# A change to a kernel

A Trainium2 kernel in raw Bass. Each change is traced through the code before it is run; then its result is given, and at the end why.

## The inputs

From the reference program:

~~~python
kernel_name = 'mk_decoder_postln_d2_seqx_r4_6eb10c'
~~~

The reference program's inputs, by name, type and shape:

~~~text
x: float32 [8, 256, 256]
ctx_1024: float32 [8, 256, 256]
fside_BxSxS2_0: float32 [8, 256, 256]
mask_BxS2_bf1: bool [8, 256]
mask_BxSxS2_ik1: int32 [8, 256, 256]
L0_attn_W: float32 [768, 256]
L0_attn_b: float32 [768]
L0_xattn_Wq: float32 [256, 256]
L0_xattn_Wk: float32 [256, 256]
L0_xattn_Wv: float32 [256, 256]
L0_xattn_Wo: float32 [256, 256]
L0_xattn_bo: float32 [256]
L0_xattn_g1: float32 [256]
L0_xattn_b1: float32 [256]
L0_xattn_g2: float32 [256]
L0_xattn_b2: float32 [256]
L0_ffn_n1_w: float32 [256]
L0_ffn_n2_w: float32 [256]
L0_ffn_wq: float32 [256, 256]
L0_ffn_wk: float32 [256, 256]
L0_ffn_wv: float32 [256, 256]
L0_ffn_wo: float32 [256, 256]
L0_ffn_qn_w: float32 [16]
L0_ffn_kn_w: float32 [16]
L0_ffn_gate_w: float32 [4, 256]
L0_ffn_e0_up: float32 [512, 256]
L0_ffn_e0_down: float32 [256, 512]
L0_ffn_e1_w1: float32 [512, 256]
L0_ffn_e1_w2: float32 [512, 256]
L0_ffn_e1_down: float32 [256, 512]
L0_ffn_e2_l1: float32 [512, 256]
L0_ffn_e2_l2: float32 [512, 512]
L0_ffn_e2_l3: float32 [512, 512]
L0_ffn_e2_l4: float32 [256, 512]
L0_ffn_e3_down: float32 [256, 256]
L0_ffn_e3_up: float32 [512, 256]
L0_ffn_e3_out: float32 [256, 512]
L1_attn_ln_w: float32 [256]
L1_attn_ln_b: float32 [256]
L1_attn_Wq: float32 [256, 256]
L1_attn_bq: float32 [256]
L1_attn_Wk: float32 [256, 256]
L1_attn_bk: float32 [256]
L1_attn_Wv: float32 [256, 256]
L1_attn_bv: float32 [256]
L1_attn_Wo: float32 [256, 256]
L1_attn_bo: float32 [256]
L1_xattn_wq_k: float32 [256, 256]
L1_xattn_wq_b: float32 [256]
L1_xattn_wk_k: float32 [256, 256]
L1_xattn_wk_b: float32 [256]
L1_xattn_wv_k: float32 [256, 256]
L1_xattn_wv_b: float32 [256]
L1_xattn_wo_k: float32 [256, 256]
L1_xattn_wo_b: float32 [256]
L1_ffn_wg: float32 [256, 8]
L1_ffn_w1: float32 [8, 256, 1024]
L1_ffn_b1: float32 [8, 1024]
L1_ffn_w2: float32 [8, 1024, 256]
L1_ffn_b2: float32 [8, 256]
~~~

## The kernel

This version passes the check below. Parts that the changes do not touch are left out, as marked.

~~~python
from contextlib import ExitStack
import numpy as np
import concourse.bass as bass
from concourse import mybir
F32 = mybir.dt.float32
F32R = mybir.dt.float32r
BF16 = mybir.dt.bfloat16
I32 = mybir.dt.int32
U32 = mybir.dt.uint32
U8 = mybir.dt.uint8
ALU = mybir.AluOpType
ACT = mybir.ActivationFunctionType
AX = mybir.AxisListType
P = 128
B, S, C = 8, 256, 256
H, D = 16, 16
CC = C // P
TT = S // P
PAIRS = H // 2
LAYERS = 5
UNITS = LAYERS * B
RING = 3
MSLOTS, ESLOTS, BANKS = 1, 1, 4
EXPERT_TILES = 8
VSTEP = 17
VROWS = 16 * VSTEP + 16
FFN, CTX = 2, 3
HID = 512
E1, DFF, CAP = 8, 1024, int(1.25 * B * S / 8)
KEEP = 192
SKIP = C - KEEP
Q_PARTS = (0, 0, 1)
K_PARTS = (0, 1, 0)
ROWS = D * len(Q_PARTS)
SHIFT = 2
# ... lines 36 to 41 stand in the diff
    def __call__(self, *label):
        key = self.name, self.known["part"], label
        self.count += self.step
        assert self.known["pass"] or not label or key not in self.known, key
        self.known[key] = self.count
        return self.sem, self.step
    def at(self, *label):
        key = self.name, self.known["part"], label
        assert not self.known["pass"] or key in self.known, key
        return self.sem, self.known.get(key, self.step)
def build(nc, t, known):
    known["part"] = "first"
    outer = ExitStack()
    with outer:
        x5_dram = nc.dram_tensor("x5_rows", [B * S, C], F32, kind="Internal").ap()
        slots_dram = nc.dram_tensor("slot_rows", [E1 * CAP, C], F32, kind="Internal").ap()
        expert_dram = nc.dram_tensor("expert_rows", [E1 * CAP, C], F32, kind="Internal").ap()
        with ExitStack() as ctx:
            attention_layers(nc, outer, ctx, t, known, x5_dram)
# ... lines 61 to 74 stand in the diff
        3: {-20: ["H"], -19: ["T"], -16: ["q"], -14: ["k"], -12: ["swap"], -10: ["xb"], -9: ["split"],
            -6: ["stack"], -4: ["v"]},
        4: {-15: ["masks"], -14: ["keys"], -13: ["T"], -10: ["q"], -9: ["xb"], -8: ["k"],
            -6: ["stack"], -5: ["turn masks"], -3: ["v"], 5: ["group"]},
    }
    AFTER = {8: ["parts", "shift"], 21: ["y0", "y1"], 23: ["yT"], 26: ["w"], 27: ["norm"]}
# ... lines 81 to 85 left out
    for u in range(UNITS):
        l, b = divmod(u, B)
        at = lambda n: PAIRS * u + n
        for where in (BEFORE[l], AFTER):
            for n, steps in where.items():
                for step in steps:
                    if not (l == 2 and step == "norm"):
                        put(at(n), ENDS if step == "parts" else OTHER, step, u, 0)
        if l == 2:
            for n, steps in EXPERT.items():
                for step in steps:
                    put(at(n), OTHER, step, u, 0)
# ... lines 98 to 110 stand in the diff
                    put(at(n), OTHER, "reload", u, kind)
        if u < B - 1:
            put(at(-10), OTHER, "x", u + 1, 0)
        if 2 <= u < 2 + EXPERT_TILES:
            put(at(3), OTHER, "expert weights", u, u - 2)
    order = []
    for at in sorted(slots):
        order += [step for _, step in sorted(slots[at], key=lambda x: x[0])]
    return order
def attention_layers(nc, outer, ctx, t, known, x5_dram):
    def sb(name, shape, dt=F32):
        return ctx.enter_context(nc.sbuf_tensor(name, shape, dt))
    def semaphore(name):
        return outer.enter_context(nc.semaphore(name))
    def signal(name, step=1):
        return Signal(name, semaphore(name), known, step)
    ident = sb("ident", [P, P])
    ident_b = sb("ident_b", [P, P], BF16)
    causal_q = sb("causal_q", [P, P], BF16)
    causal_k = sb("causal_k", [P, P], BF16)
    rope_swap = sb("rope_swap", [P, P])
    head_sum = sb("head_sum", [P, 2 * CC, 2 * H])
    head_spread = sb("head_spread", [2 * H, 2 * CC, P])
    rope_cos = sb("rope_cos", [P, S])
    rope_sin = sb("rope_sin", [P, S])
    sum_cols = sb("sum_cols", [P, 32])
# ... lines 137 to 142 left out
    WEIGHT_OF = {kind: sb(f"weight_{kind}", [P, CC, C]) for kind in "qkvw"}
# ... lines 144 to 155 left out
    HTF = sb("hTf", [P, CC, S])
    KT = [up1b[:, k, :].rearrange("p (c s) -> p c s", c=CC) for k in range(2)]
    QK = sb("qk", [P, 2, CC, S])
    CB = QK[:, 0, :, :]
    MASKS = [QK[:, n, :, :].bitcast(I32) for n in range(2)]
    TMP = sb("tmp", [P, 2, CC, S])
    SP = sb("split", [P, 4, CC * S], F32R)
    QKS = [sb(f"stack{k}", [P, PAIRS, 2, S], F32R) for k in range(RING)]
    V = [sb(f"v{k}", [P, TT, VROWS]) for k in range(RING)]
    PR = sb("probs", [P, 5, 2, TT, S])
    HID_A, HID_B = [sb(f"hidden{k}", [P, 4, S]) for k in range(2)]
    HID_C = PR[:, 4, :, :, :].rearrange("p a b c -> p (a b) c")
    O = sb("o", [P, 4, S])
    Y = sb("y", [P, TT, C])
    YT = sb("yT", [P, CC, S])
    T = [sb(f"t{k}", [P, TT, C]) for k in range(2)]
    NQ = [l2[:, k, 0:S].bitcast(BF16).rearrange("p (a s) -> p a s", a=TT) for k in range(RING)]
    NK = [l2[:, k, S:2 * S].bitcast(BF16).rearrange("p (a s) -> p a s", a=TT) for k in range(RING)]
    GP = [l3[:, k, :].rearrange("p (a s) -> p a s", a=TT) for k in range(2)]
# ... lines 175 to 177 left out
    MV = [sb(f"amv{k}", [P, TT, 2]) for k in range(4)]
    VE = [sb(f"ave{k}", [P, 3, TT]) for k in range(4)]
    RSTD = [sb(f"arstd{k}", [P, 3, TT]) for k in range(4)]
    RATIO = sb("ratio", [P, B, 2, TT])
    MX = sb("mx", [P, TT, 2, PAIRS])
    MB = sb("max_parts", [P, TT, 2, SHIFT, PAIRS])
    MT = sb("mT", [SHIFT * H, S], F32R)
    RS = sb("rs", [P, TT, H])
    NT = TMP[0:2 * H, 0, 0, :]
    GT = sb("gt", [P, 10, TT, 4])
    GM = sb("gmx", [P, 6, TT])
    MSLOT = [ctx.enter_context(nc.psum_tensor(f"mslot{i}", [P, 2, TT, S], F32)) for i in range(MSLOTS)]
    ESLOT = [ctx.enter_context(nc.psum_tensor(f"eslot{i}", [P, 2, TT, S], F32)) for i in range(ESLOTS)]
    BANK = [ctx.enter_context(nc.psum_tensor(f"bank{i}", [P, 2, S], F32)) for i in range(BANKS)]
    bank_filled = signal("bank_filled")
# ... lines 193 to 198 stand in the diff
    maxed = signal("maxed")
    dve_step = signal("dve_step")
    act_step = signal("act_step")
    pool_step = signal("pool_step")
    dve_chain = signal("dve_chain")
    pool_chain = signal("pool_chain")
# ... lines 205 to 211 left out
    stack_in = [[signal(f"stack_in{k}{c}", 16) for c in range(CC)] for k in range(RING)]
    shift_in = [[signal(f"shift_in{k}{a}", 16) for a in range(2)] for k in range(RING)]
# ... lines 214 to 217 left out
    COL = {n: i for i, n in enumerate(
# ... lines 219 to 231 left out
    values = lambda u, kt, h: V[u % RING][:, kt, VSTEP * h:VSTEP * h + 32]
    heads_of = lambda u, tt: V[u % RING][:, tt, 0:VSTEP * H].rearrange("p (h d) -> p h d", d=VSTEP)
    eps_f, eps_n = 1.1920929e-07, 1e-5
    layer = lambda u: u // B
# ... lines 236 to 242 left out
    with nc.Block() as block:
        @block.sync
        def _(sp):
            sp.dma_start(Y[:, 0, 0:P], t["causal_q"]).then_inc(consts_in, 16)
            sp.dma_start(Y[:, 1, 0:P], t["causal_k"]).then_inc(consts_in, 16)
# ... lines 248 to 251 left out
        def _(pool):
# ... lines 253 to 255 left out
            pool.memset(sum_cols[:, 0:D], 0.0)
            pool.memset(sum_cols[:, D:32], 1.0)
            for k in range(RING):
                pool.memset(V[k][:, :, :], 1.0)
        @block.vector
        def _(dve):
            for k in range(RING):
# ... lines 263 to 266 left out
            dve.tensor_copy(ident_b[:, :], ident[:, :])
            dve.tensor_copy(causal_q[:, :], Y[:, 0, 0:P])
            dve.tensor_copy(causal_k[:, :], Y[:, 1, 0:P])
    block = ctx.enter_context(nc.Block())
    ORDER = schedule()
    def bank_of(*label):
        return BANK[known.get(("bank", label), 0)]
    def mixing(u, p):
        if layer(u) == 4 and p % 2 == 0:
            return mixed.at(u, p)
        return bank_filled.at("o", u, p // 2)
    def shift_transfer(u, a):
        first, end = shift_rows(layer(u))
# ... lines 280 to 288 stand in the diff
              "down": dve_read}
    def reader(label):
        kind, u = label[:2]
        if kind == "v":
            return dve_read if layer(u) in VROW else act_read
        if kind in ("q", "k"):
            return act_read if layer(u) in (2, 3) else dve_read
        return READER[kind]
    def last_stack(u):
        return [stack_in[u % RING][c].at(u) for c in range(CC)]
    @block.tensor
# ... lines 300 to 306 stand in the diff
                pe.wait_ge(*reader(last_in_bank[at]).at(*last_in_bank[at]))
            last_in_bank[at] = label
            known["bank", label] = at
            return BANK[at]
        def transposes(label, src):
            ps = bank(*label)
            for c in range(CC):
                for tt in range(TT):
                    mm = pe.transpose(ps[:, c, tt * P:(tt + 1) * P], src[:, tt, c * P:(c + 1) * P], ident[:, :])
            mm.then_inc(*bank_filled(*label))
        def turn(u):
            l, b = divmod(u, B)
            if l == 0:
                pe.wait_ge(*x_in[b].at())
                transposes(("T", u), X[b])
            elif l == 4:
                pe.wait_ge(*pool_step.at("x", u - B))
                transposes(("T", u), X[b])
            else:
                pe.wait_ge(*pool_step.at("h", u))
                transposes(("T", u), HN)
        def source(u):
            l = layer(u)
            if l == 1:
                pe.wait_ge(*act_read.at("TC", u))
# ... lines 332 to 336 left out
        def project(kind, u, src):
            pe.wait_ge(*weight_in[kind].at(layer(u)))
            ps = bank(kind, u)
            for co in range(CC):
                for ci in range(CC):
                    mm = pe.matmul(ps[:, co, :], WEIGHT_OF[kind][:, ci, co * P:(co + 1) * P], src[:, ci, :],
                                   start=ci == 0, stop=ci == CC - 1)
            mm.then_inc(*bank_filled(kind, u))
        def project_rows(kind, u, src):
            pe.wait_ge(*weight_in[kind].at(layer(u)))
            ps = bank(kind, u)
            for tt in range(TT):
                for ci in range(CC):
                    mm = pe.matmul(ps[:, tt, :], src[:, ci, tt * P:(tt + 1) * P], WEIGHT_OF[kind][:, ci, :],
                                   start=ci == 0, stop=ci == CC - 1)
            mm.then_inc(*bank_filled(kind, u))
        def rotary_partners(u):
            for n, kind in enumerate(("q", "k")):
                pe.wait_ge(*act_read.at(kind, u))
                ps = bank(kind + "2", u)
                pe.matmul(ps[:, :, :], rope_swap[:, :], QK[:, n, :, :], start=True, stop=True)\
                    .then_inc(*bank_filled(kind + "2", u))
        def head_sums(u):
            ps = bank("sums", u)
            pe.wait_ge(*act_step.at("sqk", u))
            for n in range(2):
                for c in range(CC):
                    mm = pe.matmul(ps[0:2 * H, 0, :], head_sum[:, n * CC + c, :], TMP[:, n, c, :],
                                   start=n + c == 0, stop=n * CC + c == 2 * CC - 1)
            mm.then_inc(*bank_filled("sums", u))
        def spread_inverses(u):
            pe.wait_ge(*dve_step.at("inverse", u))
            for n, kind in enumerate(("q", "k")):
                ps = bank(kind + "2", u)
# ... lines 371 to 400 stand in the diff
            mm.then_inc(*max_filled(u, p))
        def turn_maxima(u):
            ps = bank("neg", u)
            pe.wait_ge(*dve_step.at("parts", u))
            for qt in range(TT):
                mm = pe.transpose(ps[0:SHIFT * H, 0, qt * P:(qt + 1) * P],
                                  MB[:, qt, :, :, :].rearrange("p a b c -> p (a b c)"), ident[:, :])
            mm.then_inc(*bank_filled("neg", u))
        def scores_for_exp(u, p):
            l = layer(u)
# ... lines 411 to 433 stand in the diff
            mm.then_inc(*exp_filled(u, p))
        def mix_four(u, g):
            l = layer(u)
            if g == 0:
                pe.wait_ge(*reader(("v", u)).at("v", u))
            ps = bank("o", u, g)
            pe.wait_ge(*exped.at(u, 2 * g + 1))
            for kt in range(TT):
                q0 = kt * P if l in CAUSAL else 0
                for j in range(4):
                    mm = pe.matmul(ps[32 * j:32 * j + 32, 0, q0:S], values(u, kt, 4 * g + j),
                                   PR[:, (2 * g + j // 2) % 4, j % 2, kt, q0:S], start=kt == 0, stop=kt == TT - 1)
            mm.then_inc(*bank_filled("o", u, g))
# ... lines 447 to 470 stand in the diff
            ps = bank("y", u, qt)
            for g in range(4):
                mm = pe.transpose(ps[:, g // 2, (g % 2) * P:(g % 2 + 1) * P], O[:, g, qt * P:(qt + 1) * P],
                                  ident[:, :])
            mm.then_inc(*bank_filled("y", u, qt))
        def expert(kind, u, w, src, kc, halves=2):
            for part in range(halves):
                ps = bank(kind, u, part)
                for j in range(2):
                    o = (2 * part + j) * P
                    for k in range(kc):
                        mm = pe.matmul(ps[:, j, :], w[:, k, o:o + P], src[:, k, :], start=k == 0, stop=k == kc - 1)
                mm.then_inc(*bank_filled(kind, u, part))
        def expert_down(u, e, src):
            ps = bank("down", u, e)
            for tt in range(TT):
                for k in range(4):
                    mm = pe.matmul(ps[:, tt, 0:KEEP], src[:, k, tt * P:(tt + 1) * P], downs[:, e, k, :],
                                   start=k == 0, stop=k == 3)
            mm.then_inc(*bank_filled("down", u, e))
        for step, u, n in ORDER:
            l = layer(u)
# ... lines 493 to 499 stand in the diff
                project("q", u, HT[u % 2])
            elif step == "k":
                project("k", u, source(u))
            elif step == "v":
                project_rows("v", u, source(u))
            elif step == "sums":
                head_sums(u)
            elif step == "spread":
# ... lines 508 to 513 stand in the diff
                turn_maxima(u)
            elif step == "exp":
                scores_for_exp(u, n)
            elif step == "mix" and l == 4:
                mix_weighted(u, n)
            elif step == "mix":
# ... lines 520 to 530 left out
            elif step == "Tf":
                pe.wait_ge(*dve_step.at("hf", u))
                transposes(("Tf", u), Y)
            elif step == "gate":
                pe.wait_ge(experts_in, 16 * len(EXPERTS))
                pe.wait_ge(*act_read.at("Tf", u))
                ps = bank("gate", u)
                for tt in range(TT):
                    for ci in range(CC):
                        mm = pe.matmul(ps[:, tt, 0:4], HTF[:, ci, tt * P:(tt + 1) * P], gate[:, ci, :],
                                       start=ci == 0, stop=ci == CC - 1)
                mm.then_inc(*bank_filled("gate", u))
# ... lines 543 to 574 left out
    def _(act):
# ... lines 576 to 586 left out
        def read_projected(kind, u):
            n, l = "qk".index(kind), layer(u)
            act.wait_ge(*bank_filled.at(kind, u))
            ps = bank_of(kind, u)
            bias = (QB, KB)[n].get(l)
            if l in (2, 3) and u > 2 * B:
                act.wait_ge(*dve_step.at("split", u - 1))
# ... lines 594 to 603 left out
            if u >= 1:
                for c in range(CC):
                    act.wait_ge(*stack_in[(u - 1) % RING][c].at(u - 1))
            high = SP[:, 2 * n, :].rearrange("p (c t) -> p c t", c=CC)
            if bias is None:
                a = act.activation(high, ps[:, :, :], ACT.Copy)
            else:
                for c in range(CC):
                    a = act.activation(high[:, c, :], ps[:, c, :], ACT.Identity, bias=col(bias, c))
# ... lines 613 to 622 stand in the diff
            if l in CAUSAL:
                for kt in range(TT):
                    e = act.activation(PR[:, k, :, kt, kt * P:S], ps[:, :, kt, kt * P:S], ACT.Exp, scale=0.25)
            else:
                e = act.activation(PR[:, k, :, :, :].rearrange("p a k q -> p (a k q)"),
                                   ps[:, :, :, :].rearrange("p a k q -> p (a k q)"), ACT.Exp, scale=0.25)
            e.then_inc(*exped(u, p))
        def hidden(kind, u, dst, func, through, halves=2):
            if through is not None:
                act.wait_ge(*through)
            for part in range(halves):
                act.wait_ge(*bank_filled.at(kind, u, part))
                act.activation(dst[:, 2 * part:2 * part + 2, :], bank_of(kind, u, part)[:, :, :], func)\
                   .then_inc(*act_read(kind, u, part))
        free = {k: None for k in range(4)}
        for step, u, n in ORDER:
            l = layer(u)
            if step == "T":
                read_turned("T", u, HT[u % 2], GAIN.get(l))
            elif step == "TC":
                read_turned("TC", u, KT[u % 2], ("g2", "b2"))
            elif step in ("q", "k"):
                read_projected(step, u)
            elif step == "v" and l not in VROW:
                act.wait_ge(*bank_filled.at("v", u))
                for tt in range(TT):
                    a = act.activation(heads_of(u, tt)[:, :, 0:D],
                                       bank_of("v", u)[:, tt, :].rearrange("p (h d) -> p h d", d=D), ACT.Copy)
                a.then_inc(*act_read("v", u))
            elif step == "sums":
                act.wait_ge(*bank_filled.at("sums", u))
                act.activation(NT, bank_of("sums", u)[0:2 * H, 0, :], ACT.Sqrt,
                               bias=eps_col[0:2 * H, :], scale=1.0 / D).then_inc(*act_read("sums", u))
            elif step == "shift":
                if u >= 1:
                    for a in range(2):
                        act.wait_ge(*shift_in[(u - 1) % RING][a].at(u - 1))
                act.wait_ge(*bank_filled.at("neg", u))
                act.activation(MT[:, :], bank_of("neg", u)[0:SHIFT * H, 0, :], ACT.Copy)\
                   .then_inc(*act_read("neg", u))
                act.wait_ge(*act_read.at("neg", u))
# ... lines 664 to 670 stand in the diff
            elif step == "yT" and l > 0:
                read_turned("yT", u, YT, None)
            elif step == "Tf":
                read_turned("Tf", u, HTF, GAIN["f"])
            elif step == "route":
                act.wait_ge(*dve_step.at("gate_sub", u))
# ... lines 677 to 692 left out
    def _(dve):
# ... lines 694 to 696 left out
        def statistics(k, src, label, mean_square):
# ... lines 698 to 706 left out
            a.then_inc(*dve_step("stat", *label))
# ... lines 708 to 721 left out
        def read_values(u):
# ... lines 723 to 726 left out
            if l == 4 and u < 4 * B + RING:
                dve.wait_ge(*pool_step.at("v_zeros", u))
# ... lines 729 to 744 left out
        def split(u):
            l = layer(u)
            full = [QK[:, n, :, :].rearrange("p a b -> p (a b)") for n in range(2)]
            for c in range(CC):
                dve.wait_ge(*stack_in[(u - 1) % RING][c].at(u - 1))
            for n, kind in enumerate("qk"):
                dve.wait_ge(*dve_read.at(kind + "2", u))
                if l == 3:
                    dve.wait_ge(*pool_step.at("cos" + kind, u))
                    then(dve.tensor_tensor(QK[:, n, :, :], QK[:, n, :, :], TMP[:, n, :, :], ALU.add))
                dve.tensor_copy(SP[:, 2 * n, :], full[n]).then_inc(*dve_step("high " + kind, u))
            for n, kind in enumerate("qk"):
                dve.wait_ge(*dve_step.at("high " + kind, u))
                a = dve.tensor_tensor(SP[:, 2 * n + 1, :], full[n], SP[:, 2 * n, :], ALU.subtract)
            a.then_inc(*dve_step("split", u))
        def maximum(u, p):
            l = layer(u)
            if p == 0 and u >= 1:
                dve.wait_ge(*dve_step.at("parts", u - 1))
# ... lines 764 to 770 left out
            a.then_inc(*maxed(u, p))
        def maxima_parts(u):
            m = MX[:, :, :, :].rearrange("p q a h -> p (q a) h")
            high, low = [MB[:, :, :, j, :].rearrange("p q a h -> p (q a) h") for j in range(2)]
            dve.wait_ge(*maxed.at(u, PAIRS - 1))
            then(dve.tensor_scalar(high.bitcast(F32R), m, -1.0, None, ALU.mult))
            dve.scalar_tensor_tensor(out=low.bitcast(F32R), in0=m, scalar=-1.0, in1=high, op0=ALU.mult, op1=ALU.subtract)\
               .then_inc(*dve_step("parts", u))
        def outputs(u, qt):
            dve.wait_ge(*bank_filled.at("y", u, qt))
# ... lines 781 to 783 left out
            dve.tensor_tensor(dst, ps[:, :, 0:D], RS[:, qt, :].unsqueeze(2).to_broadcast([P, H, D]), ALU.mult)\
               .then_inc(*dve_read("y", u, qt))
        def residual(u):
            l, b = divmod(u, B)
            t_, x_ = T[u % 2][:, :, :], X[b][:, :, :]
            if u >= 2:
                dve.wait_ge(*pool_step.at("x", u - 2))
# ... lines 791 to 800 left out
            else:
                dve.wait_ge(*pool_step.at("xb", u))
                dve.tensor_tensor(t_, ps[:, :, :], x_, ALU.add).then_inc(*dve_read("w", u))
            dve.wait_ge(*dve_read.at("w", u))
        def routing(u):
# ... lines 806 to 822 left out
            then(dve.tensor_reduce(m(4), g(1), AX.X, ALU.add))
            then(dve.reciprocal(m(4), m(4)))
            then(dve.tensor_tensor(g(8), g(1), wide(4), ALU.mult))
            then(dve.tensor_tensor(g(8), g(8), g(7), ALU.mult))
            then(dve.tensor_reduce(m(5), g(8), AX.X, ALU.add))
            then(dve.tensor_scalar(m(5), m(5), 1e-8, None, ALU.add))
            then(dve.reciprocal(m(5), m(5)))
            then(dve.tensor_tensor(g(9), g(8), wide(5), ALU.mult))
        def read_gate(u):
            dve.wait_ge(*bank_filled.at("gate", u))
            dve.tensor_scalar(GT[:, 2, :, :], bank_of("gate", u)[:, :, 0:4], 3.4028235e38, -3.4028235e38,
# ... lines 834 to 836 left out
            dve.tensor_tensor(GT[:, 0, :, :], GT[:, 2, :, :],
                              GM[:, 0, :].unsqueeze(2).to_broadcast([P, TT, 4]), ALU.subtract)\
               .then_inc(*dve_step("gate_sub", u))
        def add_expert(u, e):
            dve.wait_ge(*bank_filled.at("down", u, e))
            ps = bank_of("down", u, e)
            for tt in range(TT):
                acc = T[u % 2][:, tt, SKIP:C]
                a = dve.scalar_tensor_tensor(out=acc, in0=ps[:, tt, 0:KEEP], scalar=GT[:, 9, tt, e:e + 1], in1=acc,
                                             op0=ALU.mult, op1=ALU.add)
            a.then_inc(*dve_read("down", u, e))
# ... lines 848 to 861 stand in the diff
                read_values(u)
            elif step == "sums":
                dve.wait_ge(*act_read.at("sums", u))
                dve.reciprocal(NT, NT).then_inc(*dve_step("inverse", u))
            elif step == "spread":
                normalise_heads(u)
# ... lines 868 to 870 left out
                split(u)
            elif step == "max":
                maximum(u, n)
            elif step == "parts":
                maxima_parts(u)
            elif step == "weight":
# ... lines 877 to 883 stand in the diff
            elif step == "y1":
                outputs(u, 1)
            elif step == "w":
                residual(u)
                statistics(u % 2, T[u % 2], (u,), l == 2)
            elif step == "scaled":
                dve.wait_ge(*pool_step.at("rstd", u))
                for tt in range(TT):
                    a = dve.tensor_scalar(Y[:, tt, :], T[u % 2][:, tt, :], RSTD[u % 2][:, 0, tt:tt + 1], None, ALU.mult)
                a.then_inc(*dve_step("hf", u))
                dve.wait_ge(*dve_step.at("hf", u))
                then(dve.tensor_tensor(T[u % 2][:, :, :], T[u % 2][:, :, :], X[b][:, :, :], ALU.add))
# ... lines 896 to 899 left out
            elif step == "e1b":
                for part in range(2):
# ... lines 902 to 904 left out
                    dve.tensor_tensor(hid, bank_of("e1b", u, part)[:, :, :], hid, ALU.mult)\
# ... lines 906 to 911 left out
    def _(pool):
# ... lines 913 to 915 left out
        def inverse_roots(k, label, eps, again=None):
            pool.wait_ge(*dve_step.at("stat", *label))
            a = pool.tensor_scalar(VE[k][:, 0, :], MV[k][:, :, 1], eps, None, ALU.add)
            n = 1
            if again is not None:
                pool.tensor_scalar(VE[k][:, 1, :], MV[k][:, :, 1], 1.0 + again, eps * again, ALU.mult, ALU.add)
                a = pool.tensor_scalar(VE[k][:, 2, :], MV[k][:, :, 1], eps, None, ALU.add)
                n = 3
            then(a)
            pool.tensor_tensor(RSTD[k][:, 0:n, :], VE[k][:, 0:n, :], powers[:, 0:n, :], ALU.pow)\
                .then_inc(*pool_step("rstd", *label))
        def centred(k, u, label, again):
            b = u % B
            pool.wait_ge(*pool_step.at("rstd", *label))
            if again:
                pool.tensor_copy(RATIO[:, b, :, :], RSTD[k][:, 1:3, :])
            for tt in range(TT):
                a = pool.tensor_scalar(X[b][:, tt, :], T[u % 2][:, tt, :], MV[k][:, tt, 0:1], RSTD[k][:, 0, tt:tt + 1],
                                       ALU.subtract, ALU.mult)
# ... lines 935 to 942 stand in the diff
                    for c in range(CC):
                        pool.wait_ge(*stack_in[(u - 1) % RING][c].at(u - 1))
                pool.tensor_scalar(m_row[:, :], mr_u8[:, :], -LOW, LOW, ALU.mult, ALU.add)\
                    .then_inc(*pool_step("m_row", u))
            elif step == "H":
                pool.wait_ge(*pool_step.at("x", u - B))
                if u > B:
                    pool.wait_ge(*bank_filled.at("T", u - 1))
                for tt in range(TT):
                    a = pool.tensor_scalar(HN[:, tt, :], X[b][:, tt, :], RATIO[:, b, 0, tt:tt + 1],
                                           RATIO[:, b, 1, tt:tt + 1], ALU.mult, ALU.mult)
                a.then_inc(*pool_step("h", u))
            elif step == "swap":
                for k, kind in enumerate(("q", "k")):
                    pool.wait_ge(*bank_filled.at(kind + "2", u))
                    qk = QK[:, k, :, :]
                    pool.tensor_tensor(qk, qk, rope_cos[:, :].unsqueeze(1).to_broadcast([P, CC, S]), ALU.mult)\
                        .then_inc(*pool_step("cos" + kind, u))
            elif step == "xb":
                if l == 4:
                    pool.wait_ge(*bank_filled.at("T", u))
                else:
                    pool.wait_ge(*pool_step.at("h", u))
                x_ = X[b][:, :, :]
                if l == 3:
                    then(pool.tensor_tensor(x_, x_, x_, ALU.add))
                pool.wait_ge(*row_in[1].at(l))
                b_ = rows[:, 1, :].unsqueeze(1).to_broadcast([P, TT, C])
                pool.tensor_tensor(x_, x_, b_, ALU.add).then_inc(*pool_step("xb", u))
            elif step == "turn masks":
                pool.wait_ge(*mask_in.at(u, 1))
                for dst, src in ((NQ, MASKS[0]), (NK, MASKS[1])):
                    a = pool.tensor_scalar(dst[u % RING], src, 4.0e9, -4.0e9, ALU.mult, ALU.add)
                a.then_inc(*pool_step("nk", u))
                if u < 4 * B + RING:
                    pool.wait_ge(*bank_filled.at("o", u - RING, PAIRS // 2 - 1))
                    for tt in range(TT):
                        a = pool.memset(heads_of(u, tt)[:, :, D:VSTEP], 0.0)
                    a.then_inc(*pool_step("v_zeros", u))
            elif step == "weight":
# ... lines 983 to 989 stand in the diff
                    inverse_roots(u % 2, (u,), eps_f)
                else:
                    inverse_roots(u % 2, (u,), eps_n, {0: eps_n, 1: eps_f}.get(l))
            elif step == "norm":
                centred(u % 2, u, (u,), l in (0, 1))
            elif step == "normf":
# ... lines 996 to 998 left out
    def _(sp):
        flat = "b p t c -> (b p) t c"
        def stack(u):
            l, k = layer(u), u % RING
            if u >= RING:
                sp.wait_ge(*exp_filled.at(u - RING, PAIRS - 1))
            for j, (a, b) in enumerate(zip(Q_PARTS, K_PARTS)):
                if j == 0 and l in (2, 3):
                    sp.wait_ge(*dve_step.at("high q", u))
                    sp.wait_ge(*dve_step.at("high k", u))
# ... lines 1009 to 1011 left out
                elif j == 1 and l in (2, 3):
                    sp.wait_ge(*dve_step.at("split", u))
# ... lines 1014 to 1025 left out
            for c in range(CC):
                ones = QKS[k][HALF * (c + 1) - 1:HALF * (c + 1), :, 1, :].bitcast(F32)
                row = slice(HALF * c + ROWS, HALF * c + ROWS + 1)
                if l == 1:
                    if u < B + RING:
                        sp.dma_start(QKS[k][row, :, 0, :].bitcast(F32), ones).then_inc(*stack_in[k][c]())
                    sp.wait_ge(*pool_step.at("m_row", u))
# ... lines 1033 to 1047 left out
        for step, u, n in ORDER:
# ... lines 1049 to 1051 left out
            elif step == "context":
                if u > B:
                    sp.wait_ge(*bank_filled.at("TC", u - 1))
                sp.dma_start(CB, t["ctx"][b:b + 1].rearrange(flat)).then_inc(*ctx_in(u))
            elif step == "mask":
                if u > B:
                    sp.wait_ge(*pool_step.at("m_row", u - 1))
                sp.dma_start(mr_u8[:, :], t["m_rows"][b:b + 1].rearrange("b o t -> (b o) t")).then_inc(*m_in(u))
            elif step == "masks":
                if u == 4 * B:
                    sp.wait_ge(*dve_step.at("split", u - 1))
                else:
                    sp.wait_ge(*pool_step.at("nk", u - 1))
                sp.dma_start(MASKS[0], t["mask"][b:b + 1].rearrange(flat)).then_inc(*mask_in(u, 0))
# ... lines 1066 to 1072 left out
            elif step == "group":
                if u >= 4 * B + 2:
                    sp.wait_ge(*dve_step.at("weighted", u - 2, PAIRS - 1))
                    sp.wait_ge(*pool_step.at("weighted", u - 2, PAIRS - 1))
                sp.dma_start(GP[u % 2], t["gpT"][b:b + 1].rearrange(flat)).then_inc(*group_in[u % 2](u))
            elif step == "stack":
                stack(u)
            elif step == "shift":
                sp.wait_ge(*act_read.at("neg", u))
                sp.dma_start(*shift_transfer(u, 1)).then_inc(*shift_in[u % RING][1](u))
# ... lines 1083 to 1088 left out
            elif step == "xb" and b == B - 1 and l in (1, 3):
                sp.wait_ge(*pool_step.at("xb", u))
# ... lines 1091 to 1095 left out
            elif step == "out":
                sp.wait_ge(*pool_step.at("x", u))
# ... lines 1098 to 1104 left out
def routed_mixture(nc, ctx, t, known, x5_dram, slots_dram, expert_dram):
    def sb(name, shape, dt=F32):
        return ctx.enter_context(nc.sbuf_tensor(name, shape, dt))
    def signal(name, step=1):
        return Signal(name, ctx.enter_context(nc.semaphore(name)), known, step)
    G = B * S // P
# ... lines 1111 to 1148 left out
    rstd = sb("rstd2", [P, G])
    half = sb("neg_half2", [P, G])
    BANK = [ctx.enter_context(nc.psum_tensor(f"pbank{i}", [P, 512], F32)) for i in range(8)]
# ... lines 1152 to 1182 left out
    UPS = [BANK[k] for k in range(2, 5)]
    DOWNS = [BANK[k] for k in range(5, 8)]
# ... lines 1185 to 1214 left out
    TURN = [BANK[k] for k in (0, 1, 5, 6)]
    def logits(pe, n):
        pe.wait_ge(*turned_by(n).at(n))
        for k in range(2):
            g = 2 * n + k
            for ci in range(CC):
                mm = pe.matmul(BANK[2][:, g * E1:(g + 1) * E1], xt[:, n % 4, ci, k * P:(k + 1) * P], wg[:, ci, :],
                               start=ci == 0, stop=ci == CC - 1)
        mm.then_inc(*pe_logits(n))
# ... lines 1224 to 1226 left out
    def _(pe):
        pe.wait_ge(*const_in.at("b2"))
        for n in range(G // 2):
# ... lines 1230 to 1232 left out
            for c in range(CC):
                for k in range(2):
                    mm = pe.transpose(TURN[n % 4][:, (2 * c + k) * P:(2 * c + k + 1) * P],
                                      x5[:, 2 * n + k, c * P:(c + 1) * P], ident[:, :])
            mm.then_inc(*pe_turned(n))
# ... lines 1238 to 1245 left out
        for n in range(ST // 2):
# ... lines 1247 to 1250 left out
            for c in range(CC):
                for k in range(2):
                    mm = pe.transpose(TURN[n % 4][:, (2 * c + k) * P:(2 * c + k + 1) * P],
                                      rows[:, 2 * n + k, c * P:(c + 1) * P], ident[:, :])
            mm.then_inc(*pe_rows(n))
# ... lines 1256 to 1260 left out
        for e in range(E1):
# ... lines 1262 to 1264 left out
            for f in range(FC):
                if ups >= 3:
                    pe.wait_ge(*act_up.at(*divmod(ups - 3, FC)))
# ... lines 1268 to 1270 left out
                for ci in range(CC):
                    mm = products(UPS[ups % 3][:, 0:CAP], (w1_high[:, ci, fs], w1_low[:, ci, fs]),
                                  (xs_high[:, ci, at], xs_low[:, ci, at]), ci == 0, ci == CC - 1)
                mm.then_inc(*pe_up(e, f))
# ... lines 1275 to 1278 left out
            for j, (c0, m) in enumerate(CH):
                if e >= 1:
                    pe.wait_ge(*dve_down.at(e - 1, j))
                for f in range(FC):
                    if j == 0:
                        pe.wait_ge(*dve_hid.at(e, f))
                    mm = products(DOWNS[j][0:m, 0:C], (hid_high[e % 2][:, f, c0:c0 + m],
                                                      hid_low[e % 2][:, f, c0:c0 + m]),
                                  (w2_high[:, f, :], w2_low[:, f, :]), f == 0, f == FC - 1)
                mm.then_inc(*pe_down(e, j))
    @block.scalar
    def _(act):
# ... lines 1291 to 1310 left out
        for e in range(E1):
            for f in range(FC):
# ... lines 1313 to 1315 left out
                if e * FC + f >= 3:
                    act.wait_ge(*dve_hid.at(*divmod(e * FC + f - 3, FC)))
# ... lines 1318 to 1325 left out
    def _(dve):
# ... lines 1327 to 1347 left out
        dve.tensor_tensor(L(0), L(2), wide(0), ALU.subtract).then_inc(*dve_done("sub"))
# ... lines 1349 to 1376 left out
        def weights_low(name, e):
            low, high, full = {"w1": (w1_low, w1_high, w1), "w2": (w2_low, w2_high, w2)}[name]
            dve.wait_ge(*act_high.at(name, e))
            dve.tensor_tensor(low[:, :, :], full[:, :, :], high[:, :, :], ALU.subtract).then_inc(*dve_low(name, e))
        weights_low("w1", 0)
        weights_low("w2", 0)
        for n in range(ST // 2):
            dve.wait_ge(*act_rows.at(n))
            at = slice(2 * n * P, (2 * n + 2) * P)
            dve.tensor_tensor(xs_low[:, :, at], TURN[n % 4][:, :].rearrange("p (a b) -> p a b", a=CC),
                              xs_high[:, :, at], ALU.subtract).then_inc(*dve_rows(n))
        for e in range(E1):
            for f in range(FC):
                dve.wait_ge(*act_up.at(e, f))
                dve.tensor_tensor(hid_low[e % 2][:, f, :], hid[:, (e * FC + f) % 3, :], hid_high[e % 2][:, f, :],
                                  ALU.subtract).then_inc(*dve_hid(e, f))
# ... lines 1393 to 1402 left out
        def normalised(k):
            dve.wait_ge(*pool_done.at("rstd", k))
# ... lines 1405 to 1425 left out
    def _(pool):
# ... lines 1427 to 1443 left out
        for k in range(4):
# ... lines 1445 to 1449 left out
            pool.tensor_tensor(rstd[:, four], ve[:, four], half[:, four], ALU.pow).then_inc(*pool_done("rstd", k))
# ... lines 1451 to 1486 left out
    out["mask"] = ahead(tiles(m))
# ... lines 1488 to 1522 left out
def kernel(**inputs):
# ... lines 1524 to 1526 left out
    known = {"pass": False}
# ... lines 1528 to 1532 left out
~~~

## The check

Each version is built for the chip and then run in the instruction-level simulator with its race detector on. The run must end, and the outputs must be finite and agree with the reference within bounds. A version can fail by a data race, a semaphore race, a deadlock, NaN or inf, wrong values, a read of memory that it has not written, or a refusal by the build. The simulator fills memory that was never written with NaN and refuses most reads of bytes that still belong to an earlier tile. The race detector takes semaphore waits and drains, with what follows from them, as order. Queue order serves between TensorE's matmuls and transposes, except in the row-tile case below; on another engine it does not order a compute instruction's write after an earlier compute instruction's read, whatever the distance. It also counts as data races, when nothing orders them, two engines on one PSUM bank and 32-partition quadrant, reads included; two matmuls from different row tiles of one tiling mode into one bank and quadrant; and two Pool instructions in which different Q7 cores both read or both write the same 16 partitions, the cores being counted from each operand's start partition. A wait on an engine's compute instruction covers its earlier compute instructions. Most reads of SBUF or PSUM bytes last written under another tensor's name are refused, padding included.

## Change 1, to the kernel above

~~~diff
--- before.py
+++ after.py
@@ -36,6 +36,7 @@
 HALF = P // 2
 LOW = -1.0e30
 CAUSAL = (0, 2)
+MASKED = (0, 2, 4)
 class Signal:
     def __init__(self, name, sem, known, step=1):
         self.name, self.sem, self.known, self.step, self.count = name, sem, known, step, 0
@@ -61,14 +62,14 @@
         known["part"] = "routed"
         with ExitStack() as ctx:
             routed_mixture(nc, ctx, t, known, x5_dram, slots_dram, expert_dram)
-ENDS, EXP, MAX, WEIGHT, OTHER, MIX = range(6)
+ENDS, MASK, EXP, MAX, WEIGHT, OTHER, MIX = range(7)
 def schedule():
     slots = {}
     def put(at, rank, *step):
         slots.setdefault(at, []).append((rank, step))
     BEFORE = {
         0: {-13: ["T"], -10: ["q"], -8: ["k"], -6: ["stack"], -4: ["v"]},
-        1: {-17: ["context"], -14: ["centre"], -13: ["H"], -12: ["T"], -11: ["TC"], -10: ["q", "mask"], -9: ["xb"],
+        1: {-17: ["context"], -14: ["context sums"], -13: ["H", "centre"], -12: ["T"], -11: ["TC"], -10: ["q", "mask"], -9: ["xb"],
             -8: ["k"], -6: ["mask row", "stack"], -4: ["v"]},
         2: {-20: ["H"], -19: ["T"], -16: ["q"], -14: ["k"], -13: ["sums"], -11: ["spread"], -9: ["split"],
             -6: ["stack"], -4: ["v"]},
@@ -98,13 +99,18 @@
         if l == 4:
             put(at(28), OTHER, "out", u, 0)
         for p in range(PAIRS):
+            if l in MASKED:
+                put(at(p), MASK, "max mask", u, p)
+                put(at(11 + p), MASK, "exp mask", u, p)
             put(at(p), MAX, "max", u, p)
             put(at(11 + p), EXP, "exp", u, p)
             if l == 4:
                 put(at(11 + p), WEIGHT, "weight", u, p)
-                put(at(13 + p), MIX, "mix", u, p)
+                put(at(12 + p), MIX, "mix", u, p)
             elif p % 2 == 1:
                 put(at(12 + p), MIX, "mix", u, p)
+        if l == 4:
+            put(at(12 + PAIRS), MIX, "mix", u, PAIRS)
         if b == B - 1 and l + 1 < LAYERS:
             for kind, n in LAST[l].items():
                 if (l, kind) != (0, "w"):
@@ -193,6 +199,7 @@
     max_filled = signal("max_filled")
     exp_filled = signal("exp_filled")
     mixed = signal("mixed")
+    summed = signal("summed")
     act_read = signal("act_read")
     dve_read = signal("dve_read")
     exped = signal("exped")
@@ -280,9 +287,9 @@
         return (QKS[u % RING][HALF * a + first:HALF * a + end, :, 0, :].bitcast(F32),
                 MT[a * SHIFT * PAIRS:(a + 1) * SHIFT * PAIRS, :].bitcast(F32))
     def weighted_free(u, p):
-        if p >= 2:
-            return mixing(u, p - 2)
-        return mixing(u - 1, PAIRS - 2 + p) if layer(u - 1) == 4 else mixing(u - 1, PAIRS - 1)
+        if p >= 3:
+            return mixing(u, p - 3)
+        return mixing(u - 1, (6, 7, 5)[p] if layer(u - 1) == 4 else PAIRS - 1)
     READER = {"T": act_read, "TC": act_read, "neg": act_read, "sums": act_read, "q2": dve_read, "k2": dve_read, "o": act_read,
               "y": dve_read, "yT": act_read, "w": dve_read, "Tf": act_read, "gate": dve_read, "e0": act_read, "e1a": act_read,
               "e1b": dve_read, "e2a": act_read, "e2b": act_read, "e2c": act_read, "e3a": act_read, "e3b": act_read,
@@ -300,7 +307,10 @@
     def _(pe):
         last_in_bank = [None] * BANKS
         turn_of = {"bank": 0}
+        filling = set()
         def bank(*label):
+            while turn_of["bank"] % BANKS in filling:
+                turn_of["bank"] += 1
             at = turn_of["bank"] % BANKS
             turn_of["bank"] += 1
             if last_in_bank[at] is not None:
@@ -371,30 +381,50 @@
                 for c in range(CC):
                     mm = pe.matmul(ps[:, c, :], head_spread[:, n * CC + c, :], NT, start=True, stop=True)
                 mm.then_inc(*bank_filled(kind + "2", u))
+        def slot_for_max(u, p):
+            n = PAIRS * u + p
+            if n >= MSLOTS:
+                pe.wait_ge(*maxed.at(*divmod(n - MSLOTS, PAIRS)))
+        def slot_for_exp(u, p):
+            n = PAIRS * u + p
+            if n >= ESLOTS:
+                pe.wait_ge(*exped.at(*divmod(n - ESLOTS, PAIRS)))
+        def mask_for_max(u, p):
+            l = layer(u)
+            if l == 4 and p == 0:
+                pe.wait_ge(*pool_step.at("nk", u))
+            slot_for_max(u, p)
+            ps = MSLOT[(PAIRS * u + p) % MSLOTS]
+            for a in range(2):
+                if l == 4:
+                    pe.matmul(ps[:, a, :, :], ident_b[:, :], NQ[u % RING][:, :, :], start=True, stop=False)
+                else:
+                    for qt in range(TT):
+                        pe.matmul(ps[:, a, qt, qt * P:(qt + 1) * P], ident_b[:, :], causal_q[:, :],
+                                  start=qt == 0, stop=False, skip_group_check=True)
+        def mask_for_exp(u, p):
+            l = layer(u)
+            slot_for_exp(u, p)
+            ps = ESLOT[(PAIRS * u + p) % ESLOTS]
+            for a in range(2):
+                if l == 4:
+                    pe.matmul(ps[:, a, :, :], ident_b[:, :], NK[u % RING][:, :, :], start=True, stop=False)
+                else:
+                    for kt in range(TT):
+                        pe.matmul(ps[:, a, kt, kt * P:(kt + 1) * P], ident_b[:, :], causal_k[:, :],
+                                  start=kt == 0, stop=False, skip_group_check=True)
         def scores_for_max(u, p):
             l = layer(u)
             if p == 0:
                 for c in range(CC):
                     pe.wait_ge(*stack_in[u % RING][c].at(u))
-                if l == 4:
-                    pe.wait_ge(*pool_step.at("nk", u))
-            n = PAIRS * u + p
-            if n >= MSLOTS:
-                pe.wait_ge(*maxed.at(*divmod(n - MSLOTS, PAIRS)))
-            ps = MSLOT[n % MSLOTS]
-            heads = (2 * p, 2 * p + 1)
+            if l not in MASKED:
+                slot_for_max(u, p)
+            ps = MSLOT[(PAIRS * u + p) % MSLOTS]
             k = shift_rows(l)[0]
-            if l in CAUSAL:
-                for a in range(2):
-                    for qt in range(TT):
-                        pe.matmul(ps[:, a, qt, qt * P:(qt + 1) * P], ident_b[:, :], causal_q[:, :],
-                                  start=qt == 0, stop=False, skip_group_check=True)
-            elif l == 4:
-                for a in range(2):
-                    pe.matmul(ps[:, a, :, :], ident_b[:, :], NQ[u % RING][:, :, :], start=True, stop=False)
             for qt in range(TT):
                 m = (qt + 1) * P if l in CAUSAL else S
-                for a, h in enumerate(heads):
+                for a, h in enumerate((2 * p, 2 * p + 1)):
                     mm = pe.matmul(ps[:, a, qt, 0:m], queries(u, h, k)[:, qt * P:(qt + 1) * P],
                                    keys(u, h, k)[:, 0:m], start=l in (1, 3), stop=l in (1, 3) or qt == TT - 1,
                                    skip_group_check=l in CAUSAL)
@@ -411,23 +441,13 @@
             if p == 0:
                 pe.wait_ge(*shift_in[u % RING][0].at(u))
                 pe.wait_ge(*shift_in[u % RING][1].at(u))
-            n = PAIRS * u + p
-            if n >= ESLOTS:
-                pe.wait_ge(*exped.at(*divmod(n - ESLOTS, PAIRS)))
-            ps = ESLOT[n % ESLOTS]
-            heads = (2 * p, 2 * p + 1)
+            if l not in MASKED:
+                slot_for_exp(u, p)
+            ps = ESLOT[(PAIRS * u + p) % ESLOTS]
             k = shift_rows(l)[1]
-            if l in CAUSAL:
-                for a in range(2):
-                    for kt in range(TT):
-                        pe.matmul(ps[:, a, kt, kt * P:(kt + 1) * P], ident_b[:, :], causal_k[:, :],
-                                  start=kt == 0, stop=False, skip_group_check=True)
-            elif l == 4:
-                for a in range(2):
-                    pe.matmul(ps[:, a, :, :], ident_b[:, :], NK[u % RING][:, :, :], start=True, stop=False)
             for kt in range(TT):
                 q0 = kt * P if l in CAUSAL else 0
-                for a, h in enumerate(heads):
+                for a, h in enumerate((2 * p, 2 * p + 1)):
                     mm = pe.matmul(ps[:, a, kt, q0:S], keys(u, h, k)[:, kt * P:(kt + 1) * P],
                                    queries(u, h, k)[:, q0:S], start=l in (1, 3), stop=l in (1, 3) or kt == TT - 1,
                                    skip_group_check=l in CAUSAL)
@@ -447,24 +467,30 @@
         def mix_weighted(u, p):
             if p == 0:
                 pe.wait_ge(*reader(("v", u)).at("v", u))
-            if p % 2 == 0:
-                bank("o", u, p // 2)
-            ps = bank_of("o", u, p // 2)
-            pe.wait_ge(*exped.at(u, p))
-            rows_of = [32 * (2 * (p % 2) + a) for a in range(2)]
+            if p < PAIRS:
+                if p % 2 == 0:
+                    bank("o", u, p // 2)
+                    filling.add(known["bank", ("o", u, p // 2)])
+                pe.wait_ge(*exped.at(u, p))
+            if p > 0:
+                pe.wait_ge(*dve_step.at("weighted", u, p - 1))
+                pe.wait_ge(*pool_step.at("weighted", u, p - 1))
             for kt in range(TT):
-                for a, r in enumerate(rows_of):
-                    pe.matmul(ps[r:r + 32, 0, :], sum_cols[:, :], PR[:, p % 3, a, kt, :], start=kt == 0, stop=False)
-            pe.wait_ge(*dve_step.at("weighted", u, p))
-            pe.wait_ge(*pool_step.at("weighted", u, p))
-            for kt in range(TT):
-                for a, r in enumerate(rows_of):
-                    mm = pe.matmul(ps[r:r + 32, 0, :], values(u, kt, 2 * p + a), PR[:, 3 + p % 2, a, kt, :],
-                                   start=False, stop=kt == TT - 1)
-            if p % 2 == 0:
-                mm.then_inc(*mixed(u, p))
-            else:
-                mm.then_inc(*bank_filled("o", u, p // 2))
+                for a in range(2):
+                    if p < PAIRS:
+                        r = 32 * (2 * (p % 2) + a)
+                        sums = pe.matmul(bank_of("o", u, p // 2)[r:r + 32, 0, :], sum_cols[:, :],
+                                         PR[:, p % 2, a, kt, :], start=kt == 0, stop=False)
+                    if p > 0:
+                        r = 32 * (2 * ((p - 1) % 2) + a)
+                        mm = pe.matmul(bank_of("o", u, (p - 1) // 2)[r:r + 32, 0, :], values(u, kt, 2 * p - 2 + a),
+                                       PR[:, 2 + (p - 1) % 3, a, kt, :], start=False, stop=kt == TT - 1)
+            if p > 0:
+                mm.then_inc(*(bank_filled("o", u, (p - 1) // 2) if p % 2 == 0 else mixed(u, p - 1)))
+            if p > 0 and p % 2 == 0:
+                filling.remove(known["bank", ("o", u, (p - 1) // 2)])
+            if p < PAIRS:
+                sums.then_inc(*summed(u, p))
         def turn_outputs(u, qt):
             if qt == 0:
                 pe.wait_ge(*act_read.at("o", u, PAIRS // 2 - 1))
@@ -493,7 +519,7 @@
             if step == "T":
                 turn(u)
             elif step == "TC":
-                pe.wait_ge(*dve_step.at("hc", u))
+                pe.wait_ge(*pool_step.at("hc", u))
                 transposes(("TC", u), CB)
             elif step == "q":
                 pe.wait_ge(*act_read.at("T", u))
@@ -508,6 +534,10 @@
                 spread_inverses(u)
             elif step == "swap":
                 rotary_partners(u)
+            elif step == "max mask":
+                mask_for_max(u, n)
+            elif step == "exp mask":
+                mask_for_exp(u, n)
             elif step == "max":
                 scores_for_max(u, n)
             elif step == "shift":
@@ -613,10 +643,14 @@
             a.then_inc(*act_read(kind, u))
         def exponentials(u, p):
             l = layer(u)
-            k = p % 3 if l == 4 else p % 4
+            k = p % 2 if l == 4 else p % 4
             if free[k] is not None:
-                act.wait_ge(*mixing(*free[k]))
-            free[k] = (u, p)
+                for through in free[k]:
+                    act.wait_ge(*through)
+            if l == 4:
+                free[k] = [summed.at(u, p), dve_step.at("weighted", u, p), pool_step.at("weighted", u, p)]
+            else:
+                free[k] = [mixing(u, p)]
             n = PAIRS * u + p
             act.wait_ge(*exp_filled.at(u, p))
             ps = ESLOT[n % ESLOTS]
@@ -664,7 +698,8 @@
                 act.dma_start(*shift_transfer(u, 0)).then_inc(*shift_in[u % RING][0](u))
             elif step == "exp":
                 exponentials(u, n)
-            elif step == "mix" and n % 2 == 1:
+            elif step == "mix" and (n % 2 == 1 if l < 4 else n in (2, 4, 6, 8)):
+                n = n if l < 4 else n - 1
                 act.wait_ge(*bank_filled.at("o", u, n // 2))
                 act.activation(O[:, n // 2, :], bank_of("o", u, n // 2)[:, 0, :], ACT.Copy)\
                    .then_inc(*act_read("o", u, n // 2))
@@ -848,14 +883,11 @@
             dve.wait_ge(*dve_read.at("down", u, e))
         for step, u, n in ORDER:
             l, b = divmod(u, B)
-            if step == "centre":
+            if step == "context sums":
                 dve.wait_ge(*ctx_in.at(u))
+                if u > B:
+                    dve.wait_ge(*pool_step.at("hc", u - 1))
                 statistics(CTX, CB, ("c", u), False)
-                dve.wait_ge(*pool_step.at("rstd", "c", u))
-                for tt in range(TT):
-                    a = dve.tensor_scalar(CB[:, tt, :], CB[:, tt, :], MV[CTX][:, tt, 0:1], RSTD[CTX][:, 0, tt:tt + 1],
-                                          ALU.subtract, ALU.mult)
-                a.then_inc(*dve_step("hc", u))
             elif step in ("q", "k") and l in (0, 1, 4):
                 low_part(step, u)
             elif step == "v" and l in VROW:
@@ -877,7 +909,7 @@
                 dve.wait_ge(*exped.at(u, n))
                 dve.wait_ge(*group_in[u % 2].at(u))
                 dve.wait_ge(*weighted_free(u, n))
-                dve.tensor_tensor(PR[:, 3 + n % 2, 0, :, :], PR[:, n % 3, 0, :, :], GP[u % 2], ALU.mult)\
+                dve.tensor_tensor(PR[:, 2 + n % 3, 0, :, :], PR[:, n % 2, 0, :, :], GP[u % 2], ALU.mult)\
                    .then_inc(*dve_step("weighted", u, n))
             elif step == "y0":
                 outputs(u, 0)
@@ -935,8 +967,14 @@
             a.then_inc(*pool_step("x", u))
         for step, u, n in ORDER:
             l, b = divmod(u, B)
-            if step == "centre":
+            if step == "context sums":
                 inverse_roots(CTX, ("c", u), eps_n)
+            elif step == "centre":
+                pool.wait_ge(*pool_step.at("rstd", "c", u))
+                for tt in range(TT):
+                    a = pool.tensor_scalar(CB[:, tt, :], CB[:, tt, :], MV[CTX][:, tt, 0:1], RSTD[CTX][:, 0, tt:tt + 1],
+                                           ALU.subtract, ALU.mult)
+                a.then_inc(*pool_step("hc", u))
             elif step == "mask row":
                 pool.wait_ge(*m_in.at(u))
                 if u > B:
@@ -983,7 +1021,7 @@
                 pool.wait_ge(*exped.at(u, n))
                 pool.wait_ge(*group_in[u % 2].at(u))
                 pool.wait_ge(*weighted_free(u, n))
-                pool.tensor_tensor(PR[:, 3 + n % 2, 1, :, :], PR[:, n % 3, 1, :, :], GP[u % 2], ALU.mult)\
+                pool.tensor_tensor(PR[:, 2 + n % 3, 1, :, :], PR[:, n % 2, 1, :, :], GP[u % 2], ALU.mult)\
                     .then_inc(*pool_step("weighted", u, n))
             elif step == "w":
                 if l == 2:
~~~

### Trace

1. Hunks, in diff order.
- `MASKED = (0, 2, 4)`; new rank `MASK` between `ENDS` and `EXP`.
- Layer 1 "centre" splits into "context sums" (-14) and "centre" (-13, after "H").
- New "max mask"/"exp mask" steps. Layer 4 "mix" moves from 13+p to 12+p, with a ninth step p=8 at 20.
- New signal `summed`; `weighted_free` gets depth 3.
- `bank()` skips banks in `filling`.
- Mask matmuls move out of the score functions (MSLOT, ESLOT).
- `mix_weighted` does the sums of p and the products of p-1.
- TC waits on Pool's "hc".
- ACT: `k = p % 2`, `free` holds lists, and O is read at n in (2,4,6,8).
- DVE/Pool: weighted tiles go to `PR[:, 2 + n % 3]`; Pool does the centring of CB.

2. Masks for max. `mask_for_max(u,p)` calls `slot_for_max`, which waits `maxed` of n-1 (MSLOTS=1). For u=16, p=0 that is maxed(15,7), so the DVE read of both banks is over. The step ranks before "exp" in the slot. Can PE stick there? max(u,p-1) lies one slot earlier on both engines, and (u,0) needs max(u-1,7) at slot 8u-1. It closes. Layers 1 and 3 keep the wait through `if l not in MASKED`.

3. Accumulation. MSLOT is [P,2,2,256] fp32, one 2 KiB bank per `a`. Between mask and scores only ESLOT matmuls can be issued, which touch other banks, so no `first_mm` clears these bits. Per the Trainium skill's PSUM page, a start clears its own bank and written quadrants only. Causal start is `qt==0`, as before the move.

4. NQ/NK. The `nk` wait moved to "max mask" p=0, the first NQ read. exp mask(u,0) comes 11 slots later on the same PE queue, so it is covered. Could Pool's turn masks(u) overwrite NK[u%3] while exp mask(u-3,7) reads it? Pool's weight(u-3,7) at slot 8u-6 waits `exped(u-3,7)`, which implies exp_filled and the earlier mask matmul; turn masks sits at 8u-5. Closed.

5. `mix_weighted` by hand.
- p=0: bank o0 enters `filling`; waits exped(u,0); sums to rows 0 and 32; `summed(u,0)`.
- p=1: waits exped(u,1) and weighted(u,0) of both engines; sums to rows 64 and 96, products of pair 0 to rows 0 and 32 from PR[2]. Same bank, different quadrants, so the start at kt=0 leaves pair 0's bits set. `mixed(u,0)`.
- p=2: o1 opens in another bank, since o0 is still in `filling`; products of pair 1 finish o0 from PR[3]; `bank_filled("o",u,0)`; o0 is removed.
- p=7: sums of 7, products of 6 from PR[2], `mixed(u,6)`.
- p=8: products of 7 from PR[3], values 14+a, `bank_filled("o",u,3)`; no sums, no `summed`.
In both kinds the signalled instruction is the last of its kind. All operands have K=128, so no row tiles differ.

6. PR slots 0 and 1. ACT exp(u,p) overwrites PR[p%2], read by the sums of p-2 and by DVE and Pool weight(p-2). `free[k]` lists exactly summed, DVE weighted and Pool weighted. Positions: exp at 11+p, sums of p-2 at 10+p, weight at 9+p; all earlier. At u=32, p=0 the entry is mixing(31,4), the last layer 3 user of PR[0]; p=1 gets mixing(31,5). For the next u, free[0] is (u,6). Closed.

7. PR slots 2 to 4. Weight p writes 2+p%3. For p>=3 it waits mixing(u,p-3), signalled at mix step p-2, slot 10+p. Across units the last users of residues 0, 1, 2 are 6, 7, 5, matching `(6, 7, 5)[p]`. For u=32, mixing(31,7) covers every layer 3 use of PR[2..3], and earlier expert reads of PR[4].

8. Cycle through the new edge? weight(u+1,0) sits at 8u+19 with rank WEIGHT and waits mixed(u,6), made by mix(u,7) at 8u+19, rank MIX: later in ORDER. Before it PE has exp(u+1,0), max(u+2,3), the masks of these two, and T(u+4). None needs a DVE or Pool step after weight(u+1,0): maxed(u+2,2) is a slot earlier, T waits Pool x(u-4) and a bank reader from earlier slots. mix(u,7) itself needs weighted(u,6), slot 17. Likewise weight(u+1,1) at slot 20 waits mix(u,8) at slot 20, which needs weighted(u,7) from slot 18. weight(u+1,2) waits mixing(u,5), slot 18. No cycle.

9. Banks. Between steps at most one bank is in `filling`; a second joins only inside an even step. At 8u+12, mix(u-1,8) was put before mix(u,0), so o(u-1,3) is released first; if its bank is next, `act_read("o",u-1,3)` comes from ACT's step n=8, before anything ACT does later. At 8u+13, y0, y1 and v use the other three. A wrap onto an open bank is prevented by the `while`. Consumers use `bank_of` with labels recorded by PE, so the rotation stays consistent between builds.

10. O. ACT writes O[:,0] of u after bank_filled("o",u,0) at slot 8u+14. The transposes y0/y1 of u-1 read O at 8u+13, earlier on PE, so covered. y0(u) at 21 waits act_read("o",u,3), made at 20.

11. Context. DVE reads CB after `ctx_in`; Pool computes rstd after `stat`, then waits its own rstd and writes CB in place; PE waits Pool "hc". SP's next load waits bank_filled TC(u-1). Is MV[3] overwritten while Pool reads it? DVE now waits `pool_step.at("hc", u - 1)` for u > B. RSTD[3] and VE[3] are Pool writes after Pool reads, which queue order does not cover; Pool waits stat("c",u), which follows DVE's wait on hc(u-1). Ordered. The Pool instruction has the form of `centred`: SBUF only, partition 0 start.

12. Removed DVE wait. DVE no longer waits rstd("c",u). Could `statistics` scratch need it? Those lines are left out; where the next "w" is one of layer 1, its statistics follows `dve.wait_ge(*dve_read.at("w", u))`, a wait on a later DVE instruction, which covers the earlier read. The pair w(u-5) then context at slot 8u-14 is adjacent before and after alike, with no ordering wait taken away between them. CB to layer 2: ACT's q(16) write waits bank_filled q(16), after TC(15) on PE.

13. Weighing. No memory is added and no fault was found. The riskiest access is the weighted write to PR[2..4] at a unit boundary, closed by `(6, 7, 5)[p]`, with the same-slot wait shown acyclic in step 8. What remains is unseen code that might name the old "hc" or depend on DVE's dropped wait. The forecast is that the version passes.

Verdict before the run: it passes the check (chance of passing: 85 in 100).

### Result

The version passed the check. It also gave the right result on a Trainium2 chip.

## Why change 1 passed

A near version failed with a data race:

~~~text
RaceCondition: Single-core race (core 0)
WRITE(probs) without proper synchronization with prior op READ(probs) which is PE instruction #6458, but this WRITE is only synchronized with PE instructions through #6446.
Prior Instruction I-8521 :  PE Matmult out=[dt.float32@bank2_set+16384:[[512, 32], [1, 256]]] in=[dt.float32@probs_set+2560:[[5120, 128], [1, 256]], dt.float32@v2_set+221:[[576, 128], [1, 32]]] start_tensor_calc=False stop_tensor_calc=False tile_size=(128, 32) tile_position=(0, 32) 
[cut]
~~~

From that version to this one:

~~~diff
--- before.py
+++ after.py
@@ -290,5 +290,5 @@
         if p >= 3:
             return mixing(u, p - 3)
-        return mixing(u - 1, PAIRS - 3 + p) if layer(u - 1) == 4 else mixing(u - 1, PAIRS - 1)
+        return mixing(u - 1, (6, 7, 5)[p] if layer(u - 1) == 4 else PAIRS - 1)
     READER = {"T": act_read, "TC": act_read, "neg": act_read, "sums": act_read, "q2": dve_read, "k2": dve_read, "o": act_read,
               "y": dve_read, "yT": act_read, "w": dve_read, "Tf": act_read, "gate": dve_read, "e0": act_read, "e1a": act_read,
~~~

The easiest place to break was the reuse of the weighted tiles `PR[:, 2 + n % 3]` at a unit boundary. In one unit, the last pairs in tiles 2, 3 and 4 are 6, 7 and 5. `(6, 7, 5)[p]` makes DVE and Pool wait for exactly those products.

The near version had `PAIRS - 3 + p`, which gives 5, 6, 7. Pair 0 of the next unit then waited only for pair 5 while overwriting the tile of pair 6. Pair 1 waited for 6 while overwriting the tile of 7. Only pair 2 waited long enough.

The message fits the first case. `probs_set+2560` is 2·1024 + 512, so tile 2, second head. `v2_set+221` is 17·13, so head 13 of pair 6. The late read is PE #6458, and the write is ordered only through #6446. The writer is cut off; it is likely Pool's product for pair 0, since Pool writes the second head.

`exped` of pair 0 does not help: its scores rank `EXP`, before the `MIX` step in the same slot that reads pair 6's products.

The deciding rule comes from the check and the message: a write needs a wait that reaches the last read. The tile rotation comes from the code.

The trace in hindsight. The forecast was right. Step 7 decided it: residues 0, 1 and 2 end with pairs 6, 7 and 5, matching the line whose near form raced. Step 5 recounts correctly: pair 6 is read from PR[2] at p=7, pair 7 from PR[3] at p=8. Step 8's slots also recount: weight(u+1,0) and mix(u,7) both at 8u+19. The pass settles, for the check, the doubt left in step 13 about unseen code that names the old "hc" or needs DVE's dropped wait; step 12 rested partly on left-out `statistics` lines. The chip run gave the right result as well.

To carry over. When a ring's depth changes to one that does not divide the number of pairs per unit, list the last user of each slot in the previous unit and check that the first writes of the next unit wait for those, not for the last pairs in plain order.
